# A change to a kernel

A Trainium2 kernel in raw Bass. Each change is traced through the code before it is run; then its result is given, and at the end why.

## The inputs

From the reference program:

~~~python
kernel_name = 'mk_sandwich_d1_jaxref_r4_1c79d3'
~~~

The reference program's inputs, by name, type and shape:

~~~text
L0_attn_hidden_states: float32 [4, 1024, 256]
L0_attn_Wq: float32 [256, 256]
L0_attn_Wk: float32 [256, 256]
L0_attn_fc1_w: float32 [16, 1]
L0_attn_fc1_b: float32 [16]
L0_attn_fc2_w: float32 [256, 16]
L0_attn_fc2_b: float32 [256]
L0_ffn_gate_w: float32 [256, 8]
L0_ffn_gate_b: float32 [8]
L0_ffn_w1: float32 [8, 256, 1024]
L0_ffn_b1: float32 [8, 1024]
L0_ffn_w2: float32 [8, 1024, 256]
L0_ffn_b2: float32 [8, 256]
~~~

## The kernel

This version passes the check below. Parts that the changes do not touch are left out, as marked.

~~~python
from contextlib import ExitStack
import numpy as np
import concourse.bass as bass
from concourse import mybir
F32 = mybir.dt.float32
F32R = mybir.dt.float32r
BF16 = mybir.dt.bfloat16
I32 = mybir.dt.int32
U32 = mybir.dt.uint32
ALU = mybir.AluOpType
ACT = mybir.ActivationFunctionType
AX_X = mybir.AxisListType.X
P = 128
EPS = 1e-5
RSQRT_MAGIC = float(0x5F3759DF)
MASKED = -1e30
B, L, D = 4, 1024, 256
NT = B * L
KC = D // P
TB = L // P
TT = NT // P
INNER = 16
HK = INNER + 1
HID = 64
NE, F = 8, 1024
FC = F // P
TM = 256
TPE = NT // TM
MAXG = 2 * NT // TM + NE
AHEAD = 2
SG = 4
SPLITS = 4
WQ = FC * D // SPLITS
STEPS = TT // SG
DONE_STEPS = (B - 1) * TB // SG
REGION = NT + TM
XW = D + 4
ONE = 1
NP = NE + 2
C_END, C_TILES, C_ROW = 0, NE, NE + NP
ID_AT, NEXT_AT = 11, 14
WORD_MAX = (1 << 17) - 1
TAB = 64 + TPE
C_ALL = C_ROW + TAB
BATCH_SENT = 2 * TB * 16
SP_ENDS = 4
END_SENT = NE * 16
SEND_FIRST = (6, 8, 11)
RSQRT_LINKS = 10
LN1_LINKS = 1 + RSQRT_LINKS
ROPE_LINKS = 3
HID_LINKS = 3
MID_LINKS = RSQRT_LINKS + 1 + 1 + RSQRT_LINKS
FIRST = 6
ROUTE_LINKS = 11
def hold(eng, sem, value, passed):
    eng.wait_ge(sem, value)
    eng.sem_inc(passed, 1)
class Chain:
    def __init__(self, eng, sem, done, links, passed=None):
        self.eng, self.sem, self.done, self.links, self.n, self.passed = eng, sem, done, links, 0, passed
    def __call__(self, ins, own=False):
        self.n += 1
        ins.then_inc(self.sem, 1)
        self.eng.wait_ge(self.sem, self.done * self.links + self.n)
        if own:
            self.eng.sem_inc(self.passed, 1)
    def end(self):
        assert self.n == self.links, (self.n, self.links)
def rsqrt(ch, out, var, work):
    dve = ch.eng
    v, y, t = work
    ch(dve.tensor_scalar(v, var, EPS, None, ALU.add))
    ch(dve.tensor_scalar(y.bitcast(I32), v.bitcast(I32), -0.5, RSQRT_MAGIC, ALU.mult, ALU.add))
    ch(dve.tensor_tensor(t, y, y, ALU.mult))
    ch(dve.tensor_tensor(t, t, v, ALU.mult))
    ch(dve.tensor_scalar(out, t, 0.375, -1.25, ALU.mult, ALU.add))
    ch(dve.tensor_tensor(t, t, out, ALU.mult))
    ch(dve.scalar_tensor_tensor(out=y, in0=t, scalar=1.875, in1=y, op0=ALU.add, op1=ALU.mult))
    ch(dve.tensor_tensor(t, y, y, ALU.mult))
    ch(dve.scalar_tensor_tensor(out=t, in0=t, scalar=-0.5, in1=v, op0=ALU.mult, op1=ALU.mult))
    ch(dve.scalar_tensor_tensor(out=out, in0=t, scalar=1.5, in1=y, op0=ALU.add, op1=ALU.mult))
def build(nc, x_in, wqT, wkT, fc1_w, fc1_b, fc2_wT, fc2_b, low_rows, gate_w, gate_b, w1, b1T, w2, b2,
          cos_t, sin_t, ident_c, mask_c, tri_c, out):
    x_rows = x_in.rearrange("b l d -> (b l) d")
    out_rows = out.rearrange("b l d -> (b l) d")
    sorted_x = nc.dram_tensor("sorted_x", [NE * REGION, XW], F32).ap()
    sum_y = nc.dram_tensor("sum_y", [NT + TM, D], F32).ap()
    with ExitStack() as ctx:
        def sb(name, shape, dt, c=ctx):
            return c.enter_context(nc.sbuf_tensor(name, shape, dt))
        def sem(name, c=ctx):
            return c.enter_context(nc.semaphore(name))
        x_all = sb("x_all", [P, TT, D], F32)
        ident = sb("ident", [P, P], F32)
        b2_all = sb("b2_all", [P, NE, D], F32)
        b1_all = sb("b1_all", [P, NE, FC], F32)
        b1_now = [sb(f"b1_now{i}", [P, FC], F32) for i in range(2)]
        iota_e = sb("iota_e", [P, NE], F32)
        steer = sb("steer", [1, C_ALL], I32)
        w_stage = [sb(f"w_stage{i}", [P, 2, FC * D], F32) for i in range(2)]
        with ExitStack() as wctx:
            w_hi0 = sb("w_hi0", [P, 2, FC * D], F32R, wctx)
            w_lo0 = sb("w_lo0", [P, 2, FC * D], F32R, wctx)
        z = [sb(f"z{s}", [P, SG, D], F32) for s in range(STEPS)]
        weights_in = [[sem(f"w{i + 1}_in{par}") for i in range(2)] for par in range(2)]
        w_hi_ready = [sem("w1_hi_ready"), sem("w2_hi_ready")]
        w_split = [sem("w1_split"), sem("w2_split")]
        xt = sb("xt", [P, TM // P, XW], F32)
        xrow = sb("xrow", [P, TB, XW], F32)
        fill = sb("fill", [P, TM // P, XW], F32)
        slot_i = sb("slot_i", [P, 2 * TB], I32)
        fwarm = sb("fwarm", [P, 16], F32)
        rows_sent = sem("rows_sent")
        tile_in = sem("tile_in")
        b1_taken = sem("b1_taken")
        passed = sem("passed")
        def load_first(sp, e, par):
            sp.dma_start(w_stage[par][:, 0, :].rearrange("p (k f) -> p k f", k=KC),
                         w1[bass.ds(e, 1), :, :].rearrange("e (k p) f -> p (e k) f", p=P)
                         ).then_inc(weights_in[par][0], 16)
        def load_second(sp, e, par):
            sp.dma_start(w_stage[par][:, 1, :].rearrange("p (c d) -> p c d", c=FC),
                         w2[bass.ds(e, 1), :, :].rearrange("e (c p) d -> p (e c) d", p=P)
                         ).then_inc(weights_in[par][1], 16)
        def send_rows(pool, which, rows):
            for i in which:
                pool.indirect_dma_start(
                    out=sorted_x, out_offset=bass.IndirectOffsetOnAxis(ap=slot_i[:, i:i + 1], axis=0),
                    in_=rows[:, i % TB, :], in_offset=None).then_inc(rows_sent, 16)
        def high_piece(act, e, par, i, q):
            act.activation(w_hi[par][:, i, q * WQ:(q + 1) * WQ], w_stage[par][:, i, q * WQ:(q + 1) * WQ],
                           ACT.Copy).then_inc(w_hi_ready[i], 1)
        def low_piece(dve, e, par, i, q):
            piece = slice(q * WQ, (q + 1) * WQ)
            dve.wait_ge(w_hi_ready[i], e * SPLITS + q + 1)
            low = dve.tensor_tensor(w_lo[par][:, i, piece], w_stage[par][:, i, piece],
                                    w_hi[par][:, i, piece].bitcast(F32), ALU.subtract)
            if q == SPLITS - 1:
                low.then_inc(w_split[i], 1)
        def take_b1(act, place, e, par):
            if type(place) is not int or place > 0:
                act.wait_ge(b1_taken, place)
            act.activation(b1_now[par][:], b1_all[:, bass.ds(e, 1), :].rearrange("p e c -> p (e c)"),
                           ACT.Copy).then_inc(b1_taken, 1)
        block = ctx.enter_context(nc.Block())
        with ExitStack() as actx:
            def sa(name, shape, dt):
                return sb(name, shape, dt, actx)
            def pa(name, shape, dt):
                return actx.enter_context(nc.psum_tensor(name, shape, dt))
            xn = sa("xn", [P, TB, D], F32)
            xT_hi = sa("xT_hi", [P, KC, L], F32R)
            xT_lo = sa("xT_lo", [P, KC, L], F32R)
            qk = sa("qk", [P, 2, KC, L], BF16)
            with ExitStack() as rctx:
                rope_a = sb("rope_a", [P, 2, L], BF16, rctx)
                rope_b = sb("rope_b", [P, 2, L], BF16, rctx)
                qkr = sb("qkr", [P, 2, KC, L], BF16, rctx)
            xrow_last = sa("xrow_last", [P, TB, XW], F32)
            sa("pad_roped", [P, 4 * L - TB * XW], F32)
            wqk_hi = sa("wqk_hi", [P, KC, 2, D], F32R)
            wqk_lo = sa("wqk_lo", [P, KC, 2, D], F32R)
            cos_sb = sa("cos_sb", [P, L], BF16)
            sin_sb = sa("sin_sb", [P, L], BF16)
            identb = sa("identb", [P, P], BF16)
            mask = sa("mask", [P, P], BF16)
            tri = sa("tri", [P, P], BF16)
            ones = sa("ones", [P, P], BF16)
            fc1w = sa("fc1w", [P, INNER], F32)
            fc1b = sa("fc1b", [P, INNER], F32)
            fc2 = sa("fc2", [P, D], F32)
            fc2_stats = sa("fc2_stats", [P, 6], F32)
            fc2_mv = sa("fc2_mv", [P, 2], F32)
            fc2c = sa("fc2c", [P, D], F32)
            fc2_hi = sa("fc2_hi", [P, D], F32R)
            fc2_parts = sa("fc2_parts", [P, D], F32R)
            lowrow = sa("lowrow", [P, 1], F32)
            gatew = sa("gatew", [P, KC, NE], F32)
            gateb = sa("gateb", [NE, 1], F32)
            ids_i = sa("ids_i", [P, TT], I32)
            ids = sa("ids", [P, TT], F32)
            place = sa("place", [P, 1], F32)
            iota_i = sa("iota_i", [P, NE], I32)
            fill_i = sa("fill_i", [P, TM // P], I32)
            stats = sa("stats", [P, TB, 6], F32)
            mv = sa("mv", [P, TB, 2], F32)
            rstd = sa("rstd", [P, TB], F32)
            shift = sa("shift", [P, TB], F32)
            nwork = sa("nwork", [P, 3, TB], F32)
            probs = sa("probs", [P, L], BF16)
            osum = sa("osum", [P, TB], F32)
            hid16 = sa("hid16", [P, TB, INNER], F32)
            hid = sa("hid", [P, TB, HID], F32)
            hidT = sa("hidT", [P, TB // 2, P], F32R)
            mstats = sa("mstats", [P, TB, 6], F32)
            mmv = sa("mmv", [P, TB, 2], F32)
            mrstd = sa("mrstd", [P, 2, TB], F32)
            mshift = sa("mshift", [P, TB], F32)
            mwork = sa("mwork", [P, 3, TB], F32)
            x3T = sa("x3T", [P, KC, L], F32)
            wqk = x3T[:].rearrange("p k n -> p (k n)")[:, 0:KC * 2 * D].rearrange("p (k i d) -> p k i d", k=KC, i=2)
            logitsT = sa("logitsT", [NE, 2, 512], F32)
            top8 = sa("top8", [P, TB, 8], F32)
            idx8 = sa("idx8", [P, TB, 8], U32)
            idxf = sa("idxf", [P, 2, TB], F32)
            onehot = sa("onehot", [P, 2, TB, NE], F32)
            chosen = sa("chosen", [P, TB, NE], BF16)
            scan_in = sa("scan_in", [P, NE, TB + 1], F32)
            scan_keep = sa("scan_keep", [P, NE, TB + 1], F32)
            carry = sa("carry", [P, NE, TB + 1], F32)
            pos = sa("pos", [P, TB, NE], F32)
            slot_w = sa("slot_w", [P, 2, TB, NE], F32)
            slot = sa("slot", [P, 2 * TB], F32)
            gdiff = sa("gdiff", [P, TB], F32)
            gexp = sa("gexp", [P, TB], F32)
            gden = sa("gden", [P, TB], F32)
            cnt = sa("cnt", [P, 6, NP], F32)
            cnt_i = sa("cnt_i", [P, 2, NP], I32)
            gm = sa("gm", [P, 4, NP], F32)
            gcol = sa("gcol", [P, 4], F32)
            gword = sa("gword", [P, 1], F32)
            ends = sa("ends", [P, NP], F32)
            done = sa("done", [P, NP], F32)
            regions = sa("regions", [P, NE], F32)
            row0 = sa("row0", [P, NP], F32)
            row_from = sa("row_from", [P, NP], F32)
            order = sa("order", [P, NP + 1], F32)
            picks = sa("picks", [P, NP], F32)
            perm = sa("perm", [P, NP, NE], F32)
            picked = sa("picked", [P, NP, NE], F32)
            id_word = sa("id_word", [P, NP], F32)
            cut_i = sa("cut_i", [P, 2], I32)
            held = sa("held", [P, NE], F32)
            most = sa("most", [P, 8], F32)
            busy_i = sa("busy_i", [P, 8], U32)
            pT = pa("pT", [P, 2, 512], F32)
            pP = pa("pP", [P, 2, 512], F32)
            pS = pa("pS", [P, 4, 512], F32)
            pA = pS[:, :, :].rearrange("p b (u d) -> p (b u) d", d=D)
            pLogT = pP[0:NE]
            pLog = pT[:, 0, 0:TB * NE]
            pWord = pP[0:1, 0, 0:P]
            pRank = pP[:, 1, 0:TB * NE]
            pTot = pP[:, 1, TB * NE:2 * TB * NE]
        with ExitStack() as ectx:
            def se(name, shape, dt):
                return sb(name, shape, dt, ectx)
            def pe_sum(name, shape, dt):
                return ectx.enter_context(nc.psum_tensor(name, shape, dt))
# ... lines 251 to 261 left out
            dest = se("dest", [P, TM // P], I32)
            y_mean = se("y_mean", [P, TM // P], F32)
            weight_ahead = se("weight_ahead", [P, TM // P], F32)
            dest_ahead = se("dest_ahead", [P, TM // P], I32)
            se("pad_weights1", [P, 2 * D - 72 + TB * XW], F32)
            y_ahead = se("y_ahead", [P, TM // P, D], F32)
            fsum = se("fsum", [P, TT], F32)
            frstd = se("frstd", [P, TT], F32)
            fwork = se("fwork", [P, 3, TT], F32)
            se("pad_rows_ahead", [P, 12 * D - TB * XW - 2 * D - 5 * TT + 432], F32)
            w_hi1 = se("w_hi1", [P, 2, FC * D], F32R)
            w_lo1 = se("w_lo1", [P, 2, FC * D], F32R)
            pL = pe_sum("pL", [P, 4, 512], F32)
            pX = pe_sum("pX", [P, KC, TM], F32)
            pY = pe_sum("pY", [P, 2, 512], F32)
        w_hi, w_lo = (w_hi0, w_hi1), (w_lo0, w_lo1)
        x_first = [sem("x_first0"), sem("x_first1")]
        x_second = sem("x_second")
        x_rest = sem("x_rest")
        ident_in = sem("ident_in")
        wqk_in = sem("wqk_in")
        consts_in = sem("consts_in")
        b2_in = sem("b2_in")
        tables_in = sem("tables_in")
        pool_set = sem("pool_set")
        set_up = sem("set_up")
        x_measured = sem("x_measured")
        ln1_link = sem("ln1_link")
        xn_stats = sem("xn_stats")
        xn_ready = sem("xn_ready")
        xn_turned = sem("xn_turned")
        xT_hi_ready = sem("xT_hi_ready")
        xT_ready = sem("xT_ready")
        projected = sem("projected")
        qk_ready = sem("qk_ready")
        rope_link = sem("rope_link")
        roped = sem("roped")
        scored = sem("scored")
        summed = sem("summed")
        mid_link = sem("mid_link")
        hid_link = sem("hid_link")
        fc2_link = sem("fc2_link")
        attn_measured = sem("attn_measured")
        attn_aggregated = sem("attn_aggregated")
        hid_ready = sem("hid_ready")
        hid_turned = sem("hid_turned")
        hidT_ready = sem("hidT_ready")
        mlp_done = sem("mlp_done")
        attn_added = sem("attn_added")
        x3_stats = sem("x3_stats")
        x3_ready = sem("x3_ready")
        x3_turned = sem("x3_turned")
        x3T_ready = sem("x3T_ready")
        logitsT_done = sem("logitsT_done")
        logitsT_ready = sem("logitsT_ready")
        logits_done = sem("logits_done")
        route_link = sem("route_link")
        gdiff_ready = sem("gdiff_ready")
        gexp_ready = sem("gexp_ready")
        chosen_ready = sem("chosen_ready")
        ranked = sem("ranked")
        ranks_read = sem("ranks_read")
        rows_ready = sem("rows_ready")
        rows_left = sem("rows_left")
        steer_link = sem("steer_link")
        steer_ready = sem("steer_ready")
        ends_ready = sem("ends_ready")
        words_ready = sem("words_ready")
        words_turned = sem("words_turned")
        ends_filled = sem("ends_filled")
        sums_cleared = sem("sums_cleared")
        tile_turned = sem("tile_turned")
        tag_saved = sem("tag_saved")
        xeT_hi_ready = sem("xeT_hi_ready")
        xeT_ready = sem("xeT_ready")
        l1_done = sem("l1_done")
        h_ready = sem("h_ready")
        h_hi_ready = sem("h_hi_ready")
        h_split = sem("h_split")
        l2_done = sem("l2_done")
        tag_link = sem("tag_link")
        y_added = sem("y_added")
        y_ready = sem("y_ready")
        y_meant = sem("y_meant")
        y_sent = sem("y_sent")
        y_left = sem("y_left")
        busy_link = sem("busy_link")
        busiest_known = sem("busiest_known")
        order_link = sem("order_link")
        plan_link = sem("plan_link")
        CONSTS = 6 + 12
        TAG_LINKS = 2
        pXa = [pT[:, i, :].rearrange("p (k n) -> p k n", k=KC) for i in (1, 0)]
        pYa = [pT[:, 1, :].rearrange("p (i d) -> p i d", d=D), pS[:, 1:3, 0:D]]
        weights_ahead = [weight_ahead, weight]
        dests_ahead = [dest_ahead, dest]
        ys_ahead = [y_ahead, y]
        def l1_bank(g, bk):
            return pP[:, 1 - bk % 2, :] if g == 0 else pS[:, bk, :]
        def turn_rows(pe, g):
            pe.wait_ge(tile_in, 16 * (g + 1))
            for k in range(KC):
                for i in range(TM // P):
                    mm = pe.transpose(pX[:, k, i * P:(i + 1) * P], xt[:, i, k * P:(k + 1) * P], ident[:])
            mm.then_inc(tile_turned, 1)
        def lower_rows(dve, g, turned):
            dve.wait_ge(xeT_hi_ready, g + 1)
            dve.tensor_tensor(xeT_lo[:], turned, xeT_hi[:].bitcast(F32), ALU.subtract).then_inc(xeT_ready, 1)
        def save_tag(dve, g):
            dve.wait_ge(tile_in, 16 * (g + 1))
            dve.tensor_copy(tag[:], xt[:, :, D:XW]).then_inc(tag_saved, 1)
        def busiest(eng):
            return eng.value_load(busy_i[0:1, 0:1].bitcast(I32), min_val=0, max_val=NE - 1)
        def fill_ends(eng, experts):
            for e in experts:
                end = eng.value_load(steer[0:1, C_END + e:C_END + e + 1], min_val=e * REGION,
                                     max_val=e * REGION + NT)
                eng.dma_start(sorted_x[bass.ds(end, TM), :].rearrange("(p a) c -> p a c", p=P),
                              fill[:]).then_inc(ends_filled, 16)
        @block.sync
        def _(sp):
            for h in range(2):
                sp.dma_start(x_all[:, h * TB // 2:(h + 1) * TB // 2, :],
                             x_rows[h * L // 2:(h + 1) * L // 2, :].rearrange("(t p) d -> p t d", p=P)
                             ).then_inc(x_first[h], 16)
            sp.dma_start(ident[:], ident_c).then_inc(ident_in, 16)
            for i, w in enumerate((wqT, wkT)):
                sp.dma_start(wqk[:, :, i, :], w.rearrange("(k p) d -> p k d", p=P)).then_inc(wqk_in, 16)
            sp.dma_start(x_all[:, TB:2 * TB, :], x_rows[L:2 * L, :].rearrange("(t p) d -> p t d", p=P)
                         ).then_inc(x_second, 16)
            for dst, src in ((fc1w[:], fc1_w.rearrange("i o -> o i").to_broadcast([P, INNER])),
                             (fc1b[:], fc1_b.rearrange("(o i) -> o i", o=1).to_broadcast([P, INNER])),
                             (gatew[:], gate_w.rearrange("(k p) e -> p k e", p=P)),
                             (gateb[:], gate_b.rearrange("(e o) -> e o", o=1)),
                             (lowrow[:], low_rows),
                             (b1_all[:], b1T)):
                sp.dma_start(dst, src).then_inc(consts_in, 16)
            for j in range(2):
                for i in range(3):
                    at = HID * j + HK * i
                    sp.dma_start(fc2[at:at + INNER, :], fc2_wT).then_inc(consts_in, 16)
                    sp.dma_start(fc2[at + INNER:at + HK, :],
                                 fc2_b.rearrange("(o d) -> o d", o=1)).then_inc(consts_in, 16)
            for b in range(2, B):
                sp.dma_start(x_all[:, b * TB:(b + 1) * TB, :],
                             x_rows[b * L:(b + 1) * L, :].rearrange("(t p) d -> p t d", p=P)).then_inc(x_rest, 16)
            sp.dma_start(b2_all[:].rearrange("p e d -> p (e d)"),
                         b2.rearrange("e d -> (e d)").rearrange("(o n) -> o n", o=1).to_broadcast([P, NE * D])
                         ).then_inc(b2_in, 16)
            sp.wait_ge(pool_set, 8)
            sp.dma_start(sum_y.rearrange("(t p) d -> p t d", p=P),
                         fill[:, 0:1, 0:D].to_broadcast([P, TT + TM // P, D])
                         ).then_inc(sums_cleared, 16)
            sp.sem_inc(ends_filled, ONE)
            sp.wait_ge(busiest_known, 1)
            e0 = busiest(sp)
            load_first(sp, e0, 0)
            load_second(sp, e0, 0)
            e1 = sp.value_load(busy_i[0:1, 2:3].bitcast(I32), min_val=0, max_val=NE - 1)
            load_first(sp, e1, 1)
            load_second(sp, e1, 1)
            sp.wait_ge(rows_sent, AHEAD * BATCH_SENT)
            for g in range(AHEAD):
                if g > 0:
                    sp.wait_ge(tile_turned, g)
                    sp.wait_ge(tag_saved, g)
                sp.dma_start(xt[:], sorted_x[bass.ds(e0 * REGION + g * TM, TM), :].rearrange("(a p) c -> p a c", p=P)
                             ).then_inc(tile_in, 16)
            sp.wait_ge(ends_ready, 1)
            fill_ends(sp, range(SP_ENDS))
        def scatter_rows(pool, i, rows, to):
            pool.indirect_dma_start(
                out=sum_y, out_offset=bass.IndirectOffsetOnAxis(ap=to[:, i:i + 1], axis=0),
                in_=rows[:, i, :], in_offset=None,
                compute_op=ALU.add).then_inc(y_sent, 16)
        @block.gpsimd
        def _(pool):
            def scatter_ahead(pool, g):
                for i in range(TM // P):
                    pool.wait_ge(y_ready, 2 * g + i + 1)
                    scatter_rows(pool, i, ys_ahead[g], dests_ahead[g])
            pool.sem_inc(rows_left, ONE)
            for dst, src in ((cos_sb, cos_t), (sin_sb, sin_t), (mask, mask_c), (tri, tri_c)):
                pool.dma_start(dst[:], src).then_inc(tables_in, 16)
            pool.memset(ones[:], 1.0).then_inc(pool_set, 1)
            pool.memset(hid[:], 0.0).then_inc(pool_set, 1)
            pool.memset(fill[:], 0.0).then_inc(pool_set, 1)
            pool.iota(ids_i[:], pattern=[[1, TT]], base=0, channel_multiplier=TT).then_inc(pool_set, 1)
            pool.iota(iota_i[:], pattern=[[1, NE]], base=0, channel_multiplier=0).then_inc(pool_set, 1)
            pool.iota(fill_i[:], pattern=[[1, TM // P]], base=NT, channel_multiplier=TM // P).then_inc(pool_set, 1)
            pool.wait_ge(pool_set, 6)
            pool.tensor_copy(fill[:, :, D], fill_i[:]).then_inc(pool_set, 1)
            pool.memset(fill[:, :, D + 1:D + 2], -1.0).then_inc(pool_set, 1)
            with pool.Fori(0, B - 1) as b:
                hold(pool, rows_ready, b + 1, passed)
                send_rows(pool, range(2 * TB), xrow)
                hold(pool, rows_sent, (b + 1) * BATCH_SENT, rows_left)
            pool.sem_inc(y_left, ONE)
            pool.wait_ge(sums_cleared, 16)
            pool.wait_ge(rows_ready, B)
            send_rows(pool, range(SEND_FIRST[0]), xrow_last)
            scatter_ahead(pool, 0)
            send_rows(pool, range(SEND_FIRST[0], SEND_FIRST[1]), xrow_last)
            hold(pool, y_sent, 32, y_left)
            scatter_ahead(pool, 1)
            send_rows(pool, range(SEND_FIRST[1], SEND_FIRST[2]), xrow_last)
            hold(pool, y_sent, 64, y_left)
            send_rows(pool, range(SEND_FIRST[2], 2 * TB), xrow_last)
        @block.scalar
        def _(act):
            act.sem_inc(gexp_ready, ONE)
            def norm_x(b):
                act.wait_ge(xn_stats, b + 1)
                act.wait_ge(xn_turned, b * 4)
                for t in range(TB):
                    act.activation(xn[:, t, :], x_all[:, b * TB + t, :], ACT.Identity, bias=shift[:, t:t + 1],
                                   scale=rstd[:, t:t + 1]).then_inc(xn_ready, 1)
            def turn_hi(b):
                act.wait_ge(projected, b * 8)
                for n in range(2 * KC):
                    h, k = n // KC, n % KC
                    act.wait_ge(xn_turned, b * 4 + n + 1)
                    act.activation(xT_hi[:, k, h * 512:(h + 1) * 512], pT[:, n % 2, :],
                                   ACT.Copy).then_inc(xT_hi_ready, 1)
            def take_qk(b, roped_before, split_from=8):
                act.wait_ge(roped, 2 * roped_before)
                for n in range(8):
                    h, i, m = n // 4, (n // 2) % 2, n % 2
                    act.wait_ge(projected, b * 8 + n + 1)
                    act.activation(qk[:, i, m, h * 512:(h + 1) * 512], pP[:, n % 2, :],
                                   ACT.Copy).then_inc(qk_ready, 1)
                    if n >= split_from:
                        piece = n - split_from
                        if piece % SPLITS == 0:
                            act.wait_ge(weights_in[0][piece // SPLITS], 16)
                        high_piece(act, 0, 0, piece // SPLITS, piece % SPLITS)
            def sum_exps(b, tiles):
                act.wait_ge(hid_ready, b + ONE)
                for t in tiles:
                    act.wait_ge(scored, b * TB + t + 1)
                    act.wait_ge(summed, b * TB + t)
                    n = (t + 1) * P
                    act.activation(probs[:, 0:n],
                                   pS[:, 2 * (t % 2):2 * (t % 2) + 2, :].rearrange("p b n -> p (b n)")[:, 0:n],
                                   ACT.Exp, scale=1.0 / D ** 0.5,
                                   accum_out=osum[:, t:t + 1]).then_inc(summed, 1)
            def take_hid(c):
                act.wait_ge(hid_turned, c + 1 + ONE)
                act.activation(hidT[:].rearrange("p g n -> p (g n)"), pT[:, 0, :],
                               ACT.Copy).then_inc(hidT_ready, 1)
            def turn_hi_ahead(g):
                act.wait_ge(tile_turned, g + 1)
                act.activation(xeT_hi[:], pXa[g], ACT.Copy).then_inc(xeT_hi_ready, 1)
            def inner_ahead(g):
                if g > 0:
                    act.wait_ge(h_split, 4 * g + ONE)
                for bk in range(4):
                    act.wait_ge(l1_done, 4 * g + bk + 1)
                    for i in range(2):
                        c = 2 * bk + i
                        a = act.activation(h[:, c, :], l1_bank(g, bk)[:, i * TM:(i + 1) * TM], ACT.Gelu,
                                           bias=b1_now[0][:, c:c + 1])
                    a.then_inc(h_ready, 1)
            def norm_x3(c, ahead=False):
                act.wait_ge(x3_stats, c + 1)
                if not ahead:
                    act.wait_ge(rows_left, c + ONE)
                out = xrow_last if ahead else xrow
                def rows(h):
                    for t in range(4 * h, 4 * h + 4):
                        act.activation(out[:, t, 0:D], x_all[:, c * TB + t, :], ACT.Identity,
                                       bias=mshift[:, t:t + 1],
                                       scale=mrstd[:, 1, t:t + 1]).then_inc(x3_ready, 1)
                rows(0)
                if ahead:
                    rows(1)
                for h in range(2):
                    if h == 1 and not ahead:
                        rows(1)
                    for k in range(KC):
                        act.wait_ge(x3_turned, c * 4 + KC * h + k + 1)
                        act.activation(x3T[:, k, h * 512:(h + 1) * 512], pT[:, k, :],
                                       ACT.Copy).then_inc(x3T_ready, 1)
                act.wait_ge(logits_done, c)
                for h in range(2):
                    act.wait_ge(logitsT_done, c * 2 + h + 1)
                    act.activation(logitsT[:, h, :], pLogT[:, h, :], ACT.Identity,
                                   bias=gateb[:, 0:1]).then_inc(logitsT_ready, 1)
            def weigh(c):
                act.wait_ge(gdiff_ready, c + 1)
                act.activation(gexp[:], gdiff[:], ACT.Exp).then_inc(gexp_ready, 1)
            norm_x(0)
            turn_hi(0)
            take_qk(0, 0)
            act.wait_ge(consts_in, 16 * CONSTS)
            sum_exps(0, range(TB))
            def batch(j, split_from=8):
                take_hid(j)
                norm_x(j + 1)
                turn_hi(j + 1)
                take_qk(j + 1, j + 1, split_from)
                norm_x3(j)
                sum_exps(j + 1, range(FIRST))
                weigh(j)
                sum_exps(j + 1, range(FIRST, TB))
            with act.Fori(0, B - 2) as j:
                batch(j)
            batch(B - 2, 2)
            for piece in range(6, 2 * SPLITS):
                high_piece(act, 0, 0, piece // SPLITS, piece % SPLITS)
            turn_hi_ahead(0)
            take_hid(B - 1)
            act.activation(warm[:, 0:1], iota_e[:, 0:1], ACT.Gelu)
            act.wait_ge(busiest_known, 1)
            take_b1(act, 0, busiest(act), 0)
            act.wait_ge(b1_taken, 1)
            inner_ahead(0)
            turn_hi_ahead(1)
            norm_x3(B - 1, ahead=True)
            act.activation(warm[:, 1:2], iota_e[:, 0:1], ACT.Exp)
            weigh(B - 1)
            inner_ahead(1)
        @block.tensor
        def _(pe):
            pe.sem_inc(hid_turned, ONE)
            pe.sem_inc(l2_done, ONE)
            def turn_x(b):
                for n in range(2 * KC):
                    h, k = n // KC, n % KC
                    if n >= 2:
                        pe.wait_ge(xT_ready, b * 4 + n - 1)
                    for u in range(4):
                        t = 4 * h + u
                        if k == 0:
                            pe.wait_ge(xn_ready, b * TB + t + 1)
                        mm = pe.transpose(pT[:, n % 2, u * P:(u + 1) * P], xn[:, t, k * P:(k + 1) * P], ident[:])
                    mm.then_inc(xn_turned, 1)
            def project(b, routed):
                pe.wait_ge(ranks_read, routed + ONE)
                for n in range(8):
                    h, i, m = n // 4, (n // 2) % 2, n % 2
                    pe.wait_ge(xT_ready, b * 4 + 2 * (h + 1))
                    if n >= 2:
                        pe.wait_ge(qk_ready, b * 8 + n - 1)
                    tok = slice(h * 512, (h + 1) * 512)
                    mo = slice(m * P, (m + 1) * P)
                    for k in range(KC):
                        for w, x in ((wqk_lo, xT_hi), (wqk_hi, xT_hi), (wqk_hi, xT_lo)):
                            mm = pe.matmul(pP[:, n % 2, :], w[:, k, i, mo], x[:, k, tok],
                                           start=(k == 0 and w is wqk_lo), stop=(k == KC - 1 and x is xT_lo))
                    mm.then_inc(projected, 1)
            def score(b, tiles):
                pe.wait_ge(attn_added, b * TB)
                for t in tiles:
                    if t == tiles[0]:
                        pe.wait_ge(roped, 2 * b + (1 if tiles[-1] < TB // 2 else 2))
                    if t >= 2:
                        pe.wait_ge(summed, b * TB + t - 1)
                    keys = (t + 1) * P
                    for a in range(0, keys, 512):
                        n = min(512, keys - a)
                        bank = pS[:, 2 * (t % 2) + a // 512, :]
                        last = a + n == keys
                        for m in range(KC):
                            mm = pe.matmul(bank[:, 0:n], qkr[:, 0, m, t * P:(t + 1) * P],
                                           qkr[:, 1, m, a:a + n], start=(m == 0), stop=(m == KC - 1 and not last))
                        if last:
                            mm = pe.matmul(bank[:, n - P:n], identb[:], mask[:], start=False, stop=True)
                    mm.then_inc(scored, 1)
            def attention_mlp(c):
                pe.wait_ge(hid_ready, c + 1 + ONE)
                for g in range(TB // 2):
                    mm = pe.transpose(pT[:, 0, g * P:(g + 1) * P],
                                      hid[:, 2 * g:2 * g + 2, :].rearrange("p t h -> p (t h)"), ident[:])
                mm.then_inc(hid_turned, 1)
                pe.wait_ge(hidT_ready, c + 1)
                pe.wait_ge(summed, (c + 1) * TB)
                for g in range(TB // 2):
                    for j in range(2):
                        rows = slice(HID * j, HID * j + 3 * HK)
                        mm = pe.matmul(pA[:, 4 * j + g, :], hidT[rows, g, :], fc2_parts[rows, :],
                                       start=True, stop=True)
                    if g % 2 == 1:
                        mm.then_inc(mlp_done, 1)
            def turn_ahead(g):
                pe.wait_ge(tile_in, 16 * (g + 1))
                for k in range(KC):
                    for i in range(TM // P):
                        mm = pe.transpose(pXa[g][:, k, i * P:(i + 1) * P], xt[:, i, k * P:(k + 1) * P], ident[:])
                mm.then_inc(tile_turned, 1)
            def first_layer_ahead(g, banks):
# ... lines 653 to 665 left out
            def second_chunk(g, c, i):
                rows = slice(i * P, (i + 1) * P)
                for s, w in ((h_lo, w_hi0), (h_hi, w_hi0), (h_hi, w_lo0)):
                    mm = pe.matmul(pYa[g][:, i, :], s[:, c, rows], w[:, 1, c * D:(c + 1) * D],
                                   start=(c == 0 and s is h_lo), stop=(c == FC - 1 and w is w_lo0))
                if c == FC - 1:
                    mm.then_inc(l2_done, 1)
            def second_layer_rows(i):
                pe.wait_ge(w_split[1], 1)
                pe.wait_ge(h_split, 4 + ONE)
                for c in range(FC):
                    second_chunk(0, c, i)
            def second_layer_ahead(chunks):
                pe.wait_ge(h_ready, 4 + 3)
                for c in chunks:
                    if c % 2 == 0:
                        pe.wait_ge(h_split, 4 + c // 2 + 1 + ONE)
                    for i in range(TM // P):
                        second_chunk(1, c, i)
            def turn_x3(c, h, rows):
                for k in range(KC):
                    if h == 1:
                        pe.wait_ge(x3T_ready, c * 4 + k + 1)
                    for u in range(4):
                        t = 4 * h + u
                        if k == 0:
                            pe.wait_ge(x3_ready, c * TB + t + 1)
                        mm = pe.transpose(pT[:, k, u * P:(u + 1) * P], rows[:, t, k * P:(k + 1) * P], ident[:])
                    mm.then_inc(x3_turned, 1)
            def gate_half(c, h):
                for k in range(KC):
                    pe.wait_ge(x3T_ready, c * 4 + KC * h + k + 1)
                    mm = pe.matmul(pLogT[:, h, :], gatew[:, k, :], x3T[:, k, h * 512:(h + 1) * 512],
                                   start=(k == 0), stop=(k == KC - 1))
                mm.then_inc(logitsT_done, 1)
            def gate(c, fronts, ahead=False):
                turn_x3(c, 0, xrow_last if ahead else xrow)
                if ahead:
                    first_layer_ahead(1, range(2, 3))
                    turn_x3(c, 1, xrow_last)
                    gate_half(c, 0)
                else:
                    pe.wait_ge(qk_ready, fronts * 8)
                    gate_half(c, 0)
                    turn_x3(c, 1, xrow)
                gate_half(c, 1)
                for t in range(TB):
                    if t % 4 == 0:
                        hold(pe, logitsT_ready, c * 2 + t // 4 + 1, passed)
                    mm = pe.transpose(pLog[:, t * NE:(t + 1) * NE], logitsT[:, t // 4, t % 4 * P:(t % 4 + 1) * P],
                                      ident[0:NE, 0:NE])
                mm.then_inc(logits_done, 1)
            def rank(c):
                pe.wait_ge(chosen_ready, c + 1)
                ch = chosen[:].rearrange("p t e -> p (t e)")
                pe.matmul(pRank, tri[:], ch, start=True, stop=True)
                pe.matmul(pTot, ones[:], ch, start=True, stop=True).then_inc(ranked, 1)
# ... lines 723 to 757 left out
        def _(dve):
# ... lines 759 to 762 left out
            def measure_x(b, tiles=range(TB)):
                for t in tiles:
                    s = dve.bn_stats(stats[:, t, :], x_all[:, b * TB + t, :])
                if tiles[-1] == TB - 1:
                    s.then_inc(x_measured, 1)
            def scale_x(b):
                hold(dve, x_measured, b + 1, passed)
                ch = Chain(dve, ln1_link, b, LN1_LINKS, passed)
                for t in range(TB):
                    s = dve.bn_aggr(mv[:, t, :], stats[:, t, :])
                ch(s)
                dve.wait_ge(xn_ready, b * TB)
                rsqrt(ch, rstd[:], mv[:, :, 1], [nwork[:, i, :] for i in range(3)])
                dve.scalar_tensor_tensor(out=shift[:], in0=mv[:, :, 0], scalar=-1.0, in1=rstd[:],
                                         op0=ALU.mult, op1=ALU.mult).then_inc(xn_stats, 1)
                ch.end()
            def turn_lo(b, pieces=range(2 * KC)):
                for n in pieces:
                    h, k = n // KC, n % KC
                    dve.wait_ge(xT_hi_ready, b * 4 + n + 1)
                    tok = slice(h * 512, (h + 1) * 512)
                    dve.tensor_tensor(xT_lo[:, k, tok], pT[:, n % 2, :], xT_hi[:, k, tok].bitcast(F32),
                                      ALU.subtract).then_inc(xT_ready, 1)
# ... lines 786 to 816 left out
            def stats_attn(c):
                for g in range(TB // 2):
                    if g % 2 == 0:
                        dve.wait_ge(mlp_done, c * (TB // 4) + g // 2 + 1)
                    for j in range(2):
                        s = dve.bn_stats(mstats[:, 2 * g + j, :], pA[:, 4 * j + g, :])
                s.then_inc(attn_measured, 1)
            def aggregate():
                for t in range(TB):
                    s = dve.bn_aggr(mmv[:, t, :], mstats[:, t, :])
                return s
            def aggregate_attn(c):
                hold(dve, attn_measured, c + 1, passed)
                aggregate().then_inc(attn_aggregated, 1)
            def split_bank(g, bk):
                cs = slice(2 * bk, 2 * bk + 2)
                dve.wait_ge(h_ready, 4 * g + bk + 1)
                dve.tensor_copy(h_hi[:, cs, :], h[:, cs, :]).then_inc(h_hi_ready, 1)
                dve.wait_ge(h_hi_ready, 4 * g + bk + 1)
                dve.tensor_tensor(h_lo[:, cs, :], h[:, cs, :], h_hi[:, cs, :].bitcast(F32),
                                  ALU.subtract).then_inc(h_split, 1)
            def weigh_rows_ahead(g, e0):
                dve.wait_ge(tag_saved, g + 1)
                ch = Chain(dve, tag_link, g, TAG_LINKS)
                me = iota_e[:, bass.ds(e0, 1)]
                dve.tensor_copy(dests_ahead[g][:], tag[:, :, 0])
                dve.scalar_tensor_tensor(out=wa[:], in0=tag[:, :, 1], scalar=me, in1=tag[:, :, 2],
                                         op0=ALU.is_equal, op1=ALU.mult)
                ch(dve.scalar_tensor_tensor(out=wb[:], in0=tag[:, :, 1], scalar=me, in1=tag[:, :, 3],
                                            op0=ALU.not_equal, op1=ALU.mult))
                ch(dve.tensor_tensor(weights_ahead[g][:], wa[:], wb[:], ALU.add))
                ch.end()
# ... lines 849 to 861 left out
            def find_busiest():
                dve.tensor_tensor(held[:], carry[:, :, TB], regions[:], ALU.subtract).then_inc(busy_link, 1)
                dve.wait_ge(busy_link, 1)
                dve.max(most[:], held[:]).then_inc(busy_link, 1)
                dve.wait_ge(busy_link, 2)
                dve.max_index(busy_i[:], most[:], held[:]).then_inc(busiest_known, 1)
            def mid(c, ahead=False):
                work = [mwork[:, i, :] for i in range(3)]
                ch = Chain(dve, mid_link, c, MID_LINKS, passed)
                dve.wait_ge(attn_aggregated, c + 1)
                rsqrt(ch, mrstd[:, 0, :], mmv[:, :, 1], work)
                for t in range(TB):
                    xt = x_all[:, c * TB + t, :]
                    s = dve.scalar_tensor_tensor(out=xt, in0=pA[:, 4 * (t % 2) + t // 2, :],
                                                 scalar=mrstd[:, 0, t:t + 1], in1=xt,
                                                 op0=ALU.mult, op1=ALU.add).then_inc(attn_added, 1)
                hold(dve, attn_added, (c + 1) * TB, passed)
                for t in range(TB):
                    s = dve.bn_stats(mstats[:, t, :], x_all[:, c * TB + t, :])
# ... lines 881 to 889 left out
                ch.end()
            def route(c, rows=xrow):
                ch = Chain(dve, route_link, c, ROUTE_LINKS, passed)
                hold(dve, logits_done, c + 1, passed)
                for t in range(TB):
                    s = dve.max(top8[:, t, :], pLog[:, t * NE:(t + 1) * NE])
# ... lines 896 to 933 left out
            def order_experts():
                dve.tensor_copy(order[:, 0:1], busy_i[:, 0:1])
                dve.tensor_copy(order[:, 1:NE - 1].rearrange("p (a b) -> p a b", b=2),
                                busy_i[:, 2:NE].rearrange("p (b a) -> p a b", b=2))
                dve.tensor_copy(order[:, NE - 1:NP + 1],
                                busy_i[:, 1:2].to_broadcast([P, 4])).then_inc(order_link, 1)
            def plan_order():
                n = [0]
                def ch(ins):
                    n[0] += 1
                    ins.then_inc(plan_link, 1)
                    dve.wait_ge(plan_link, n[0])
# ... lines 946 to 970 left out
                def ch(ins):
                    n[0] += 1
                    ins.then_inc(steer_link, 1)
                    dve.wait_ge(steer_link, n[0])
# ... lines 975 to 1056 left out
            def split_ahead(pieces):
                for piece in pieces:
                    if piece % SPLITS == 0:
                        dve.wait_ge(weights_in[0][piece // SPLITS], 16)
                    low_piece(dve, 0, 0, piece // SPLITS, piece % SPLITS)
# ... lines 1062 to 1112 left out
        def load_sums(sp, s):
            sp.dma_start(y_sum[s], y_tiles[:, s * SG:(s + 1) * SG, :]).then_inc(sum_in[s], 16)
        def is_last(e):
            return type(e) is int and e == NE - 1
        def over_tiles(eng, start, first, none, tile, roomy=False, between=None, halving=False):
            def rest(e, who, par, n, base):
                if roomy:
# ... lines 1120 to 1149 left out
            def expert(pair, par, part=0):
# ... lines 1151 to 1171 left out
                with eng.If(n >= 1):
                    first(e, who, then, pair, par, base)
                    with eng.If(n >= 2):
                        rest(e, who, par, n, base)
# ... lines 1176 to 1194 left out
        def _(sp):
            def tile_word(sp, g):
                return sp.value_load(steer[0:1, bass.ds(C_ROW + g, 1)], min_val=0,
                                     max_val=2 * (NE * REGION - TM) - 1)
            def load_tile(sp, word):
                hold(sp, rows_sent, (word & 1) * BATCH_SENT + (B - 1) * BATCH_SENT, passed)
                hold(sp, ends_filled, (word & 1) * END_SENT + ONE, passed)
                sp.dma_start(xt[:], sorted_x[bass.ds(word >> 1, TM), :].rearrange("(a p) c -> p a c", p=P)
                             ).then_inc(tile_in, 16)
            def start(e, pair, par, base):
                if type(e) is not int:
                    word = sp.value_load(steer[0:1, bass.ds(C_TILES + 2 + e, 1)], min_val=0, max_val=WORD_MAX)
                    who = (word >> ID_AT) & 7
                    hold(sp, w_split[0], e + 1, passed)
                    load_first(sp, who, par)
                    hold(sp, w_split[1], e + 1, passed)
                    load_second(sp, who, par)
            def tile(e, who, par, g):
                word = tile_word(sp, g + 2 - AHEAD)
                hold(sp, tile_turned, g + 2, passed)
                hold(sp, tag_saved, g + 2, passed)
                load_tile(sp, word)
            sp.wait_ge(steer_ready, 2)
# ... lines 1218 to 1228 left out
            def between(base):
                hold(sp, y_left, base + ONE, passed)
                for i in range(2):
                    sp.wait_ge(w_split[i], NE)
                for s in range(DONE_STEPS):
                    load_sums(sp, s)
            def first(e, who, then, pair, par, g):
                tile(e, who, par, g)
            over_tiles(sp, start, first, None, tile, between=between)
            hold(sp, y_left, total + ONE, passed)
            hold(sp, tile_in, total * 16 + 32, passed)
            for s in range(DONE_STEPS, STEPS):
                load_sums(sp, s)
        @block.gpsimd
        def _(pool):
            pool.wait_ge(steer_ready, 2)
            def tile(e, who, par, g):
                for i in range(TM // P):
                    hold(pool, y_ready, 2 * g + i + 1, passed)
                    scatter_rows(pool, i, y, dest)
                hold(pool, y_sent, (g + 1) * 32, y_left)
            def first(e, who, then, pair, par, g):
                tile(e, who, par, g)
            over_tiles(pool, None, first, None, tile)
        @block.scalar
        def _(act):
            def turn_hi(g):
                act.wait_ge(tile_turned, g + 1)
                act.activation(xeT_hi[:], pX[:], ACT.Copy).then_inc(xeT_hi_ready, 1)
            def take_bank(par, g, bk):
                act.wait_ge(l1_done, 4 * g + bk + 1)
                for i in range(2):
                    c = 2 * bk + i
                    a = act.activation(h[:, c, :], pL[:, bk, i * TM:(i + 1) * TM], ACT.Gelu,
                                       bias=b1_now[par][:, c:c + 1])
                a.then_inc(h_ready, 1)
                if bk == 0:
                    act.wait_ge(l2_done, 2 * g + ONE)
                act.wait_ge(h_ready, 4 * g + bk + 1)
                act.activation(h_hi[:, 2 * bk:2 * bk + 2, :], h[:, 2 * bk:2 * bk + 2, :],
                               ACT.Copy).then_inc(h_hi_ready, 1)
            def tile(e, who, par, g):
                act.wait_ge(b1_taken, e + 1)
                act.wait_ge(h_split, 4 * g + ONE)
                for bk in range(4):
                    take_bank(par, g, bk)
                turn_hi(g + 1)
            def first(e, who, then, pair, par, g):
                act.activation(warm[:, bass.ds(e, 1)], iota_e[:, 0:1], ACT.Gelu)
                if not is_last(e):
# ... lines 1279 to 1294 left out
            def none(e, then, pair, par, base):
                if not is_last(e):
                    act.wait_ge(l2_done, 2 * base + ONE)
                    for i in range(2):
                        act.wait_ge(weights_in[1 - par][i], (pair + par + 1) * 16)
                        for q in range(SPLITS):
                            high_piece(act, e + 1, 1 - par, i, q)
                    take_b1(act, e + 1, then, 1 - par)
            act.wait_ge(steer_ready, 2)
            turn_hi(AHEAD)
            over_tiles(act, None, first, none, tile, halving=True)
        @block.tensor
        def _(pe):
            def start(e, pair, par, base):
                hold(pe, w_split[0], e + 1, passed)
            def tile(e, who, par, g):
                hi, lo = w_hi[par], w_lo[par]
# ... lines 1312 to 1324 left out
                for c in range(FC):
                    if c % 2 == 0:
                        pe.wait_ge(h_split, 4 * g + c // 2 + 1 + ONE)
                    for i in range(TM // P):
# ... lines 1329 to 1332 left out
                        if c == FC - 1:
                            mm.then_inc(l2_done, 1)
            def first(e, who, then, pair, par, g):
                tile(e, who, par, g)
            pe.wait_ge(steer_ready, 2)
            pe.wait_ge(y_added, 2 + ONE)
            over_tiles(pe, start, first, None, tile, roomy=True)
        @block.vector
        def _(dve):
            def split_bank(g, bk):
                cs = slice(2 * bk, 2 * bk + 2)
                dve.wait_ge(h_hi_ready, 4 * g + bk + 1)
                dve.tensor_tensor(h_lo[:, cs, :], h[:, cs, :], h_hi[:, cs, :].bitcast(F32),
                                  ALU.subtract).then_inc(h_split, 1)
            def weigh_rows(who, g):
                dve.wait_ge(y_left, g + ONE)
                dve.wait_ge(tag_saved, g + 1)
                ch = Chain(dve, tag_link, g, TAG_LINKS)
                me = iota_e[:, bass.ds(who, 1)]
                dve.tensor_copy(dest[:], tag[:, :, 0])
                dve.scalar_tensor_tensor(out=wa[:], in0=tag[:, :, 1], scalar=me, in1=tag[:, :, 2],
                                         op0=ALU.is_equal, op1=ALU.mult)
                ch(dve.scalar_tensor_tensor(out=wb[:], in0=tag[:, :, 1], scalar=me, in1=tag[:, :, 3],
                                            op0=ALU.not_equal, op1=ALU.mult))
                ch(dve.tensor_tensor(weight[:], wa[:], wb[:], ALU.add))
                ch.end()
# ... lines 1359 to 1370 left out
            def tile(e, who, par, g):
                dve.wait_ge(l2_done, 2 * g + ONE)
                for bk in range(4):
                    split_bank(g, bk)
                lower_rows(dve, g + 1, pX[:])
                weigh_rows(who, g)
                save_tag(dve, g + 1)
                for i in range(TM // P):
                    take_rows(who, g, i)
            def first(e, who, then, pair, par, g):
                dve.wait_ge(l2_done, 2 * g + ONE)
                if not is_last(e):
# ... lines 1383 to 1401 left out
            def none(e, then, pair, par, base):
                if not is_last(e):
                    for i in range(2):
                        dve.wait_ge(weights_in[1 - par][i], (pair + par + 1) * 16)
                        for q in range(SPLITS):
                            low_piece(dve, e + 1, 1 - par, i, q)
            dve.wait_ge(steer_ready, 2)
            over_tiles(dve, None, first, none, tile, halving=True)
        with ExitStack() as octx:
            def sm(name):
                return sem(name, octx)
# ... lines 1413 to 1416 left out
            OUT_LINKS = 1 + RSQRT_LINKS
            out_tiles = out_rows.rearrange("(t p) d -> p t d", p=P)
            GROUPS = ((0, 3), (3, 6), (6, 8))
            @block.sync
            def _(sp):
                for s in range(STEPS):
                    sp.wait_ge(out_ready, s + 1)
                    sp.dma_start(out_tiles[:, s * SG:(s + 1) * SG, :], z[s][:]).then_inc(stored, 16)
                sp.wait_ge(stored, 16 * STEPS)
            @block.vector
            def _(dve):
                def root(v):
                    s0, s1 = GROUPS[v]
                    part = slice(s0 * SG, s1 * SG)
                    ch = Chain(dve, out_link, v, OUT_LINKS)
                    dve.wait_ge(act_squared, s1 * SG)
                    ch(dve.tensor_scalar(fsum[:, part], fsum[:, part], 1.0 / D, None, ALU.mult))
                    rsqrt(ch, frstd[:, part], fsum[:, part], [fwork[:, i, part] for i in range(3)])
                    ch.end()
                def apply(v):
                    for s in range(*GROUPS[v]):
                        for u in range(SG):
                            t = s * SG + u
                            last = dve.scalar_tensor_tensor(out=z[s][:, u, :], in0=y_sum[s][:, u, :],
                                                            scalar=frstd[:, t:t + 1], in1=x_all[:, t, :],
                                                            op0=ALU.mult, op1=ALU.add)
                        last.then_inc(out_ready, 1)
# ... lines 1444 to 1447 left out
            def _(act):
                for t in range(TT):
                    if t % SG == 0:
                        act.wait_ge(sum_in[t // SG], 16)
                    act.activation(z[t // SG][:, t % SG, :], y_sum[t // SG][:, t % SG, :], ACT.Square,
                                   accum_out=fsum[:, t:t + 1]).then_inc(act_squared, 1)
def low_rows():
    at = np.arange(P) % HID // HK
    return np.where(at == 2, np.float32(-1.0), np.float32(0.0))[:, None]
def constants():
    inv = np.float32(32.0) ** (-np.arange(0, D, 2, dtype=np.float32) / np.float32(D))
    ang = np.arange(L, dtype=np.float32)[None, :] * inv.astype(np.float32)[:, None]
    row, col = np.arange(P)[:, None], np.arange(P)[None, :]
    return {
        "cos_t": np.cos(ang),
        "sin_t": np.sin(ang),
        "ident_c": (row == col).astype(np.float32),
        "mask_c": np.where(col > row, np.float32(MASKED), np.float32(0.0)),
        "tri_c": (row < col).astype(np.float32),
    }
def kernel(**inputs):
# ... lines 1469 to 1490 left out
    args = [nc.dram_tensor(k, v.shape, mybir.dt.from_np(v.dtype), kind="ExternalInput").ap() for k, v in arrays.items()]
    args.append(nc.dram_tensor("out", [B, L, D], F32, kind="ExternalOutput").ap())
# ... lines 1493 to 1496 left out
~~~

## The check

Each version is built for the chip and then run in the instruction-level simulator with its race detector on. The run must end, and the outputs must be finite and agree with the reference within bounds. A version can fail by a data race, a semaphore race, a deadlock, NaN or inf, wrong values, a read of memory that it has not written, or a refusal by the build. The simulator fills memory that was never written with NaN and refuses most reads of bytes that still belong to an earlier tile.

## Change 1, to the kernel above

~~~diff
--- before.py
+++ after.py
@@ -46,6 +46,7 @@
 SP_ENDS = 4
 END_SENT = NE * 16
 SEND_FIRST = (6, 8, 11)
+BURST = 4
 RSQRT_LINKS = 10
 LN1_LINKS = 1 + RSQRT_LINKS
 ROPE_LINKS = 3
@@ -454,7 +455,10 @@
             pool.memset(fill[:, :, D + 1:D + 2], -1.0).then_inc(pool_set, 1)
             with pool.Fori(0, B - 1) as b:
                 hold(pool, rows_ready, b + 1, passed)
-                send_rows(pool, range(2 * TB), xrow)
+                for first in range(0, 2 * TB, BURST):
+                    if first > 0:
+                        hold(pool, rows_sent, b * BATCH_SENT + first * 16, passed)
+                    send_rows(pool, range(first, first + BURST), xrow)
                 hold(pool, rows_sent, (b + 1) * BATCH_SENT, rows_left)
             pool.sem_inc(y_left, ONE)
             pool.wait_ge(sums_cleared, 16)
~~~

### Trace

1. Hunks, in order.
 - The constant `BURST = 4` is new. It touches no memory.
 - In the Pool loop `pool.Fori(0, B - 1)`, the single `send_rows(pool, range(2 * TB), xrow)` becomes four calls of four columns. A `hold` on `rows_sent` is added before bursts 4, 8 and 12, incrementing `passed`. Touched: `slot_i`, `xrow`, `sorted_x`, `rows_sent`, `passed`.

2. Coverage of indices. `TB = L // P = 8`, so `range(0, 16, 4)` gives first = 0, 4, 8, 12. The calls cover i = 0..3, 4..7, 8..11 and 12..15. Inside, `rows[:, i % TB, :]` takes tiles 0..3, 4..7, 0..3, 4..7, and `slot_i[:, i:i + 1]` takes columns 0..15. Those are the same sixteen DMAs in the same order, with none missing or repeated.

3. Semaphore values, first trip. `BATCH_SENT = 2*8*16 = 256`. For b = 0 the waits are 64, 128, 192, then 256. Before the wait for 64, four DMAs have been issued, each with `.then_inc(rows_sent, 16)`, for a total of 64. Before 128 there are eight, and before 192 twelve. Each wait equals everything issued so far, so each can be met, and only by all of it.

4. Middle and last trips. For b = 1 the base is 256, already required by the closing hold of b = 0; the waits are 320, 384, 448, 512. For b = 2 they are 576, 640, 704, 768. The Trainium skill page on DMA warns that an intermediate count across in-flight DMAs sharing a semaphore does not tell which have landed. Here no later DMA is issued before the wait, so every threshold is the full sum. Could a later increment stand in for an earlier one? No: the later burst follows the wait on Pool.

5. Does any other engine wait on `rows_sent` at a value that changes meaning? SP has `sp.wait_ge(rows_sent, AHEAD * BATCH_SENT)`, which is 512, the end of b = 1. Batch 2 starts only behind Pool's own wait for 512, so all 32 DMAs of batches 0 and 1 are needed. `load_tile` holds at 768 or 1024: the loop ends at 768 and the last batch adds 6 + 2 + 3 + 5 = 16 sends through `xrow_last`, reaching 1024. Both thresholds remain as they were.

6. Could the added stalls deadlock? During the new waits Pool needs only completion of its own DMAs. The burst's sources were released by `hold(pool, rows_ready, b + 1, passed)`, and no DMA in it waits for another engine. ACT waits in `norm_x3` on `rows_left` at c + ONE, which Pool still increments once per trip after 256·(b+1). The route body is partly left out, but its wait on Pool progress can only be delayed, since no increment was removed.

7. Lifetime of `xrow` and `slot_i`. Longer sending widens the interval in which both are read. What stops the next overwrite of `xrow`? In `norm_x3`, `act.wait_ge(rows_left, c + ONE)` stands before the activations: for c = 1 it needs 2, which is ONE plus the increment after rows_sent reached 256. The final hold is kept, so all sixteen reads are complete. The writers of `slot_i` and of the tag columns are in left-out lines of route; the semaphore they could use for release, `rows_left`, keeps its meaning.

8. `passed` gains 3 increments per trip, 9 in total. No printed line waits on it; `hold` and `Chain` only increment it from several engines. No printed threshold can be met early by these nine.

9. The name `first` is now a local int in the first Pool function. The later blocks define `first` as functions inside their own `_`, and `scatter_ahead` does not refer to it, so nothing is shadowed. `b * BATCH_SENT + first * 16` multiplies the loop value by a constant and adds a constant, like the existing `(b + 1) * BATCH_SENT` and the SP form `(word & 1) * BATCH_SENT + (B - 1) * BATCH_SENT`. The wait operand is thus arithmetic of a kind already formed here.

10. DRAM side. Scatters into `sorted_x` are now more ordered than before. SP reads of the busiest expert's first tiles after 512 overlap batch 2 in time, as before, with rows already placed; the bursts give no new address. `ends_filled` and `sums_cleared` are untouched, and no space is allocated.

11. Weighing. No fault emerged. The riskiest new access is a burst read of `xrow` late in the trip, against ACT's next write; `hold(pool, rows_sent, (b + 1) * BATCH_SENT, rows_left)` with ACT's wait on `rows_left` closes it. The forecast is a pass, at the cost of slower sends.

Verdict before the run: it passes the check (chance of passing: 95 in 100).

### Result

The version passed the check. It also gave the right result on a Trainium2 chip.

## Why change 1 passed

A near version failed with a semaphore race:

~~~text
SemaphoreRace: Pool (I-223) waits for semaphore $108 rows_sent >= 16, which can be met by Pool (I-214) (incremented it to 16) and also by Pool (I-217) (incremented it to 32): on hardware the wait may pass after either.
~~~

From that version to this one:

~~~diff
--- before.py
+++ after.py
@@ -47,5 +47,5 @@
 END_SENT = NE * 16
 SEND_FIRST = (6, 8, 11)
-IN_FLIGHT = 2
+BURST = 4
 RSQRT_LINKS = 10
 LN1_LINKS = 1 + RSQRT_LINKS
@@ -456,8 +456,8 @@
             with pool.Fori(0, B - 1) as b:
                 hold(pool, rows_ready, b + 1, passed)
-                for i in range(2 * TB):
-                    if i >= IN_FLIGHT:
-                        hold(pool, rows_sent, b * BATCH_SENT + (i - IN_FLIGHT + 1) * 16, passed)
-                    send_rows(pool, (i,), xrow)
+                for first in range(0, 2 * TB, BURST):
+                    if first > 0:
+                        hold(pool, rows_sent, b * BATCH_SENT + first * 16, passed)
+                    send_rows(pool, range(first, first + BURST), xrow)
                 hold(pool, rows_sent, (b + 1) * BATCH_SENT, rows_left)
             pool.sem_inc(y_left, ONE)
~~~

The easiest place to break is the new intermediate wait on `rows_sent`, a semaphore shared by every send. It holds because `hold(pool, rows_sent, b * BATCH_SENT + first * 16, passed)` asks for all increments issued so far: 64, 128 and 192 in the first trip, then 256 at the closing hold. With nothing else outstanding, no different set of increments can meet it.

The near version waited for `(i - IN_FLIGHT + 1) * 16`. At i = 2 in the first trip that is 16, with two sends already issued. Either completion supplies 16, and the message says this of I-214 and I-217, most likely sends 0 and 1. The rule that two increments with no order between them must not both be able to meet a wait comes from the message. The DMA page of the Trainium skill gives the hardware ground: completion of DMAs is not ordered, and a shared semaphore can fill from a later DMA.

In both versions `hold(pool, rows_sent, (b + 1) * BATCH_SENT, rows_left)` requires the full 256 per batch before `xrow` is released. The near wait therefore only throttled issue, and harm from it on a chip is not shown (not run).

The trace in hindsight. The forecast was right. Steps 3 and 4 decided it: thresholds 64, 128, 192, 256, then 320 to 512 and 576 to 768, each equal to everything issued. The result settles the doubt in step 9 that the loop-value expression might not build; that step had only the likeness of other expressions. It also supports step 6, which rested partly on left-out route lines for the absence of a deadlock. Step 7 left the writers of `slot_i` open for the same reason; the pass found no race there on the simulated run.

To carry over. When a wait is put between DMAs that share one completion semaphore, check that its threshold equals the sum of all increments issued before it, or that each increment it leaves out is ordered after those it counts; a sliding window with a later DMA still in flight, and not ordered after the counted ones, does not meet that.
